# A change to a kernel

A Trainium2 kernel in raw Bass. Each change is traced through the code before it is run; then its result is given, and at the end why.

## The inputs

From the reference program:

~~~python
kernel_name = 'mk_prb_d1_jaxref_r8_4bef2e'
_drawn_inputs = setup_inputs
def setup_inputs(seed: int=0):
    np.random.seed(seed)
    _w = jnp.asarray
    def _L0_attn_setup():
        import jax, jax.numpy as jnp
        import numpy as np
        N_HEAD = 16
        HEAD_SIZE = 128
        EMBED = 128
        MULTI_HEAD_SIZE = HEAD_SIZE // N_HEAD
        B, S = (4, 256)
        key = jax.random.key(seed)
        k1, k2, k3, k4 = jax.random.split(key, 4)
        x = jax.random.normal(k1, (B, S, EMBED), dtype=jnp.float32)
        w_qkv = jax.random.normal(k2, (3 * HEAD_SIZE, EMBED), dtype=jnp.float32) * 0.02
        w_proj = jax.random.normal(k3, (EMBED, HEAD_SIZE), dtype=jnp.float32) * 0.02
        b_proj = jax.random.normal(k4, (EMBED,), dtype=jnp.float32) * 0.02
        return {'x': x, 'w_qkv': w_qkv, 'w_proj': w_proj, 'b_proj': b_proj}
    _L0_attn_in = _L0_attn_setup()
    def _L0_ffn_setup():
        import jax, jax.numpy as jnp
        import numpy as np
        D_IN, D_H, D_OUT = (128, 128, 128)
        D_MOE = 512
        N_EXPERTS = 8
        TOP_K = 2
        key = jax.random.key(seed)
        ks = jax.random.split(key, 10)
        s = lambda d: 1.0 / np.sqrt(d)
        x = jax.random.normal(ks[0], (2, 256, D_IN), dtype=jnp.float32)
        W_in = jax.random.normal(ks[1], (D_IN, D_H), dtype=jnp.float32) * s(D_IN)
        b_in = jnp.zeros((D_H,), jnp.float32)
        W_gate = jax.random.normal(ks[2], (D_H, N_EXPERTS), dtype=jnp.float32) * s(D_H)
        b_gate = jnp.zeros((N_EXPERTS,), jnp.float32)
        W1 = jax.random.normal(ks[3], (N_EXPERTS, D_H, D_MOE), dtype=jnp.float32) * s(D_H)
        b1 = jnp.zeros((N_EXPERTS, D_MOE), jnp.float32)
        W2 = jax.random.normal(ks[4], (N_EXPERTS, D_MOE, D_H), dtype=jnp.float32) * s(D_MOE)
        b2 = jnp.zeros((N_EXPERTS, D_H), jnp.float32)
        W_out = jax.random.normal(ks[5], (D_H, D_OUT), dtype=jnp.float32) * s(D_H)
        b_out = jnp.zeros((D_OUT,), jnp.float32)
        return {'x': x, 'W_in': W_in, 'b_in': b_in, 'W_gate': W_gate, 'b_gate': b_gate, 'W1': W1, 'b1': b1, 'W2': W2, 'b2': b2, 'W_out': W_out, 'b_out': b_out}
    _L0_ffn_in = _L0_ffn_setup()
    _d = {'L0_attn_x': _L0_attn_in['x'], 'L0_attn_w_qkv': _L0_attn_in['w_qkv'], 'L0_attn_w_proj': _L0_attn_in['w_proj'], 'L0_attn_b_proj': _L0_attn_in['b_proj'], 'L0_ffn_W_in': _L0_ffn_in['W_in'], 'L0_ffn_b_in': _L0_ffn_in['b_in'], 'L0_ffn_W_gate': _L0_ffn_in['W_gate'], 'L0_ffn_b_gate': _L0_ffn_in['b_gate'], 'L0_ffn_W1': _L0_ffn_in['W1'], 'L0_ffn_b1': _L0_ffn_in['b1'], 'L0_ffn_W2': _L0_ffn_in['W2'], 'L0_ffn_b2': _L0_ffn_in['b2'], 'L0_ffn_W_out': _L0_ffn_in['W_out'], 'L0_ffn_b_out': _L0_ffn_in['b_out']}
    _x0 = _d['L0_attn_x']
    _d['L0_attn_x'] = jax.random.normal(jax.random.fold_in(jax.random.key(seed), 1), (1, 2048, 128), dtype=_x0.dtype)
    del _x0
    return _d
def setup_inputs(seed=0):
    import zlib
    import numpy as np
    out = dict(_drawn_inputs(seed))
    spreads = {'L0_ffn_b_in': (0.0, 0.1),
     'L0_ffn_b_gate': (0.0, 0.1),
     'L0_ffn_b1': (0.0, 0.492),
     'L0_ffn_b2': (0.0, 0.356),
     'L0_ffn_b_out': (0.0, 0.1)}
    factors = {'L0_attn_w_qkv': 8.0, 'L0_attn_w_proj': 8.0, 'L0_attn_b_proj': 8.994}
    for name, (base, spread) in spreads.items():
        noise = np.random.default_rng([zlib.crc32(name.encode()), seed]).standard_normal(out[name].shape)
        drawn = base * np.exp(spread * noise) if base else spread * noise
        out[name] = jnp.asarray(drawn.astype(out[name].dtype))
    for name, factor in factors.items():
        out[name] = (out[name] * factor).astype(out[name].dtype)
    return out
~~~

## The kernel

This version passes the check below. Parts that the changes do not touch are left out, as marked.

~~~python
import concourse.bass as bass
from concourse import mybir
from contextlib import ExitStack
FP32 = mybir.dt.float32
FP32R = mybir.dt.float32r
I32 = mybir.dt.int32
U32 = mybir.dt.uint32
ALU = mybir.AluOpType
ACT = mybir.ActivationFunctionType
AX = mybir.AxisListType
def attention_moe_kernel(nc, x, w_qkv, w_proj, b_proj, w_in, b_in, w_gate, b_gate,
                         w1, b1, w2, b2, w_out, b_out, out):
    P = 128
    S, D = x.shape[1], x.shape[2]
    NT = S // P
    NE, _, DM = w1.shape
    HC = DM // P
    BK = 512
# ... lines 19 to 24 stand in the diff
    SCALE = 1.0 / float(D // HEADS) ** 0.5
    EPS = 1e-5
    LOWEST = -3.0e38
    ctx = ExitStack()
    with ctx:
        def sb(name, shape, dt=FP32):
            return ctx.enter_context(nc.sbuf_tensor(name, shape, dt))
        def sem(name):
            return ctx.enter_context(nc.semaphore(name))
# ... lines 34 to 36 left out
        xnT_hi = sb("xnT_hi", [P, S], FP32R)
        xnT_lo = sb("xnT_lo", [P, S], FP32R)
        v_hi = sb("v_hi", [P, NT, D], FP32R)
        v_lo = sb("v_lo", [P, NT, D], FP32R)
        q_hi = sb("q_hi", [P, BK], FP32R)
        q_lo = sb("q_lo", [P, BK], FP32R)
        probs = sb("probs", [P, S])
        pt_hi = sb("pt_hi", [P, 2, NT, 2 * P], FP32R)
# ... lines 45 to 50 left out
        mm_hi = sb("mm_hi", [P, D], FP32R)
        mm_lo = sb("mm_lo", [P, D], FP32R)
        vt_hi = sb("vt_hi", [P, 2, D], FP32R)
        vt_lo = sb("vt_lo", [P, 2, D], FP32R)
        gate_w = sb("gate_w", [P, 2, P], FP32R)
        wpT = sb("wpT", [P, D])
        wo_sb = sb("wo_sb", [P, D])
# ... lines 58 to 64 stand in the diff
        b1_col = sb("b1_col", [P, NE, HC])
        b2_sb = sb("b2_sb", [P, NE, D])
        stats = sb("stats", [P, NT, 6])
        mv = sb("mv", [P, NT, 2])
        veps = sb("veps", [P, NT])
        std = sb("std", [P, NT])
        rstd = sb("rstd", [P, NT])
        newton = sb("newton", [P, NT])
        nmr = sb("nmr", [P, NT])
# ... lines 74 to 82 left out
        both = sb("both", [P, NT, NE])
# ... lines 84 to 105 left out
        xgT_hi = sb("xgT_hi", [P, BK], FP32R)
        xgT_lo = sb("xgT_lo", [P, BK], FP32R)
# ... lines 108 to 114 left out
        t_rows = w2_sb[:, S:2 * S].rearrange("p (j d) -> p j d", d=D)
# ... lines 116 to 120 left out
        moeT = w2_sb[:, S:2 * S]
        midT = oT_all[:, NT // 2:NT, :].rearrange("p (b c) n -> p b c n", b=2)
        b1_rows = mid[0:NE * HC, 0, 0:P]
        def raw(ap):
            return ap.bitcast(FP32)
        ps_s = ctx.enter_context(nc.psum_tensor("ps_s", [P, NR, BK], FP32))
        ps_t = ctx.enter_context(nc.psum_tensor("ps_t", [P, 2, BK], FP32))
# ... lines 128 to 134 stand in the diff
            pT_done pt_hi_ready pt_lo_ready pv_done oT_copied
            route_link gap_ready e2_ready both_ready prefix_done slots_ready experts_ready scattered
            w1_split w2_loaded xn_act_ready ln_bias_ready w1_hi_ready
            xg_loaded xgT_done xgT_hi_ready xgT_lo_ready l1_done l1_copied midT_done midT_ready
            y_done y_ready combined moe_link moeT_done moeT_ready
# ... lines 140 to 145 left out
        def expert_of(eng, first, n):
            _, values = nc.values_load_multi_w_load_instructions(
                texp[0:1, bass.ds(first, n)], engines=[eng.engine], min_val=0, max_val=NE - 1,
                skip_runtime_bounds_check_because="a count of experts that is clamped to the last one")
            return list(values)
# ... lines 151 to 161 stand in the diff
            xv = x.rearrange("o (p j) e -> p (o j) e", p=P)
# ... lines 163 to 177 stand in the diff
            sp.dma_start(w2v[:, 0:NE // 2], w2_src[:, 0:NE // 2]).then_inc(Z["w2_loaded"], 16)
            xg_src = slots_in.rearrange("(t p) d -> p t d", p=P)
            y_dst = slots_out.rearrange("(t p) d -> p t d", p=P)
            def load_xg(b):
                sp.dma_start(xg[:, :, :], xg_src[:, bass.ds(b * TB, TB), :]).then_inc(Z["xg_loaded"], 16)
            def store_y(b, h):
                sp.wait_ge(Z["y_ready"], b * TB + (2 * h + 2))
                sp.dma_start(y_dst[:, bass.ds(b * TB + 2 * h, 2), :], y_sb[:, 2 * h:2 * h + 2, :]).then_inc(s_y[h], 16)
            sp.wait_ge(Z["scattered"], 16 * TOPK * NT)
            sp.wait_ge(Z["w1_split"], NE)
# ... lines 188 to 191 left out
            with sp.Fori(0, MB - 2) as b:
                store_y(b, 0)
                sp.wait_ge(Z["xgT_done"], b + 2)
# ... lines 195 to 200 left out
            for r in range(NR):
                sp.wait_ge(Z["out_added"], r + 1)
                sp.dma_start(ov[:, TB * r:TB * (r + 1), :], x_sb[:, TB * r:TB * (r + 1), :]).then_inc(Z["stored"], 16)
# ... lines 204 to 212 stand in the diff
                      allow_small_or_imprecise_dtypes=True).then_inc(Z["consts"], 1)
            pool.iota(thr[:, :], pattern=[[P, NT]], base=0, channel_multiplier=0,
# ... lines 215 to 227 stand in the diff
                pool.wait_ge(Z["w1_hi_ready"], e + 1)
                pool.tensor_tensor(w1_lo[:, e, :], w1_raw[:, e % 2, :], raw(w1_hi[:, e, :]),
                                   ALU.subtract).then_inc(Z["w1_split"], 1)
            pool.wait_ge(Z["zeroed"], 32)
            pool.wait_ge(Z["slots_ready"], 1)
            pool.wait_ge(Z["rows_ready"], NT // 2)
            for j in range(NT):
# ... lines 235 to 241 stand in the diff
            pool.wait_ge(Z["x_biased"], 1)
            pool.tensor_tensor(x_sb[:, :, :], x_sb[:, :, :], bsum[:, 0:1, :].to_broadcast([P, NT, D]),
                               ALU.add).then_inc(Z["x_biased"], 1)
            for h in range(2):
                pool.wait_ge(s_y[h], 16 * MB)
            pool.wait_ge(Z["y_done"], MT)
# ... lines 248 to 255 left out
        def _(act):
            act.preload_act_table(ACT.Sqrt)
            wv_ = w_qkv.rearrange("(t p) e -> p t e", p=P)
            act.dma_start(w_raw[:, 0:3, :], wv_).then_inc(Z["w_loaded"], 16)
            act.dma_start(w_raw[:, 3, :], w_proj).then_inc(Z["w_loaded"], 16)
            act.dma_start(w_raw[:, 4, :], w_in).then_inc(Z["w_loaded"], 16)
            act.dma_start(wo_sb[:, :], w_out).then_inc(Z["w_loaded"], 16)
            act.dma_start(wg_sb[:, :], w_gate).then_inc(Z["w_loaded"], 16)
            act.dma_start(bin_col[:, :], b_in.rearrange("(p a) -> p a", a=1)).then_inc(Z["w_loaded"], 16)
            act.dma_start(b1_rows, b1.rearrange("e (c p) -> (e c) p", p=P)).then_inc(Z["w_loaded"], 16)
            def rows(v, n):
# ... lines 267 to 279 stand in the diff
            act.activation(vt_hi[:, 1, :], w_raw[:, 4, :], ACT.Copy).then_inc(Z["w_hi_ready"], 1)
            act.activation(mm_hi[:, :], ps_m[:, 0:D], ACT.Copy).then_inc(Z["w_hi_ready"], 1)
            act.activation(b1_col[:, :, :].rearrange("p e c -> p (e c)"), ps_m[:, 3 * D:3 * D + NE * HC],
                           ACT.Copy).then_inc(Z["w_hi_ready"], 1)
            def normalise(r):
                if r >= 2:
                    act.wait_ge(Z["xT_done"], r - 1)
# ... lines 287 to 300 stand in the diff
            for r in range(NR):
# ... lines 302 to 323 stand in the diff
                    if tr:
                        if b == 0 and (c - 1) % 2 == 0 and not (exact(it) and i < 5):
                            act.wait_ge(Z["pv_done"], it * 2 + ((c - 1) // 2 - 1))
                        act.wait_ge(Z["pT_done"], (i - 1) * NR + (b + 1))
                        act.activation(pt_hi[:, (c - 1) // 2 % 2, TB * b:TB * (b + 1), P * ((c - 1) % 2):P * ((c - 1) % 2 + 1)],
                                       ps_t[:, b % 2, :].rearrange("k (c q) -> k c q", q=P),
                                       ACT.Copy).then_inc(Z["pt_hi_ready"], 1)
                    if scores:
                        if b == 0:
                            act.wait_ge(Z["neg_max_ready"], i + 1)
                        act.activation(probs[:, BK * b:BK * (b + 1)], ps_s[:, b, :], ACT.Exp,
                                       bias=neg_max[:, c % 2:c % 2 + 1],
                                       accum_out=sums[:, bass.ds(i * NR + b, 1)]).then_inc(Z["exp_done"], 1)
                    if between[b]:
                        between[b]()
            def copy_o(g):
# ... lines 340 to 353 stand in the diff
            step(0, 5)
            step(0, 6, between=(None, None, lambda: xgT_split(0), None))
            copy_o(1)
            def moe_relu(b, u, e):
# ... lines 358 to 361 left out
                for c in range(HC):
                    act.activation(midT[:, (u - 1) % 2, c, :], ps_t[:, (u - 1) % 2, P * c:P * (c + 1)], ACT.Relu,
                                   bias=b1_col[:, bass.ds(e, 1), c]).then_inc(Z["midT_ready"], 1)
# ... lines 365 to 376 left out
            def attention_group(it):
# ... lines 378 to 382 left out
                step(it, 6)
                copy_o(it * 2 + 1)
            with act.Fori(1, NR - 1) as it:
                attention_group(it)
            step(NR - 1, 3)
            step(NR - 1, 4, scores=False)
# ... lines 389 to 395 stand in the diff
            count = {"ln": 0, "route": 0, "sums": 0}
            def link(key, inst):
                count[key] += 1
# ... lines 399 to 429 stand in the diff
                for j in range(TB * r, TB * r + 2):
# ... lines 431 to 441 stand in the diff
            dve.tensor_tensor(mm_lo[:, :], ps_m[:, 0:D], raw(mm_hi[:, :]), ALU.subtract).then_inc(Z["w_lo_ready"], 1)
            for r in range(NR):
# ... lines 444 to 467 stand in the diff
                    for b in range(NR):
                        dve.wait_ge(Z["scores_done"], i * NR + (b + 1))
                        dve.tensor_reduce(bank_max[:, c % 2, b:b + 1], ps_s[:, b, :], AX.X, ALU.max).then_inc(Z["part_max"], 1)
                        if early[b]:
                            early[b]()
                    dve.wait_ge(Z["part_max"], (i + 1) * NR)
                    dve.tensor_reduce(neg_max[:, c % 2:c % 2 + 1], bank_max[:, c % 2, :], AX.X, ALU.max,
                                      negate=True).then_inc(Z["neg_max_ready"], 1)
                for b in range(NR):
                    if tr:
                        G = (c - 1) // 2 % 2
                        at = (slice(None), G, slice(TB * b, TB * (b + 1)), slice(P * ((c - 1) % 2), P * ((c - 1) % 2 + 1)))
                        dve.wait_ge(Z["pt_hi_ready"], (i - 1) * NR + (b + 1))
                        dve.tensor_tensor(pt_lo[at], ps_t[:, b % 2, :].rearrange("k (c q) -> k c q", q=P),
                                          raw(pt_hi[at]), ALU.subtract).then_inc(Z["pt_lo_ready"], 1)
                    if between[b]:
                        between[b]()
            def bc_e(t):
                return t[:, :].unsqueeze(2).to_broadcast([P, NT, NE])
            def route(make, *at, **how):
                if count["route"]:
                    dve.wait_ge(Z["route_link"], count["route"])
                make(*at, **how).then_inc(Z["route_link"], 1)
                count["route"] += 1
            desc_b = desc[:, :].unsqueeze(1).to_broadcast([P, NT, NE])
            every = (slice(None),) * 3
            def pick_first(one):
                route(dve.tensor_tensor, eq[every], eq[every], desc_b, ALU.mult)
                route(dve.tensor_reduce, pick[:, :], eq[every], AX.X, ALU.max)
# ... lines 497 to 503 stand in the diff
                route(dve.tensor_reduce, top1[:, :], lg[every], AX.X, ALU.max)
            def route_first():
                route(dve.tensor_tensor, eq[every], lg[every], bc_e(top1), ALU.is_equal)
                pick_first(one1)
            def route_second():
# ... lines 509 to 512 left out
                dve.tensor_tensor(gap[:, :], top2[:, :], top1[:, :], ALU.subtract).then_inc(Z["gap_ready"], 1)
            def route_both():
# ... lines 515 to 518 left out
            def route_counts():
# ... lines 520 to 525 left out
            def route_tiles():
# ... lines 527 to 531 left out
            def route_bases():
# ... lines 533 to 537 left out
            def route_slots():
# ... lines 539 to 546 left out
            def route_experts():
                route(dve.tensor_tensor, cmp[every], tile_no[:, :].unsqueeze(2).to_broadcast([P, MT, NE]),
                      tiles_c[:, :].unsqueeze(1).to_broadcast([P, MT, NE]), ALU.is_ge)
                route(dve.tensor_reduce, texp_f[:, :], cmp[every], AX.X, ALU.add)
                dve.wait_ge(Z["route_link"], count["route"])
                dve.tensor_scalar(texp[:, :], texp_f[:, :], float(NE - 1), None, ALU.min).then_inc(Z["experts_ready"], 1)
            def route_gates():
                dve.wait_ge(Z["e2_ready"], 1)
# ... lines 555 to 565 stand in the diff
            step(0, 5)
            step(0, 6, between=(None, None, lambda: xgT_low(0), None))
            def l1_copy(b, u):
# ... lines 569 to 572 left out
                dve.tensor_copy(mid[:, u % 2, :], ps_s[:, u % 2, :]).then_inc(Z["l1_copied"], 1)
# ... lines 574 to 611 left out
            with dve.Fori(1, NR - 1) as it:
                for n in range(TB):
                    j = it * ZB + (2 * n - ZB)
                    step(it, 3 + n, early=(None, None, None, (lambda: q_low(it + 2)) if n == 0 else None),
                         between=(None, None, lambda: weigh(j, 2 * n, it - 1), lambda: combine(j, 2 * n)))
# ... lines 617 to 625 left out
            for r in range(NR):
# ... lines 627 to 629 left out
                dve.tensor_tensor(o_sb[:, r % 2, :, :], ps_t[:, r % 2, :].rearrange("q (j d) -> q j d", d=D),
                                  rinv[:, TB * r:TB * (r + 1)].unsqueeze(2).to_broadcast([P, TB, D]),
                                  ALU.mult).then_inc(Z["o_ready"], 1)
# ... lines 633 to 636 left out
        def _(pe):
            def product(dst, lhs, rhs, start=True, stop=True):
                (lh, ll), (rh, rl) = lhs, rhs
                pe.matmul(dst, lh, rh, start=start, stop=False)
                pe.matmul(dst, lh, rl, start=False, stop=False)
# ... lines 642 to 648 stand in the diff
            pe.transpose(ps_m[:, 3 * D:3 * D + NE * HC], b1_rows, ident[0:NE * HC, 0:NE * HC])
            pe.transpose(ps_m[:, D:2 * D], w_raw[:, 2, :], ident[:, :]).then_inc(Z["wT_done"], 1)
            pe.transpose(ps_o[:, 0:D], w_raw[:, 3, :], ident[:, :])
            pe.wait_ge(Z["winT_ready"], 1)
            pe.matmul(ps_o[:, D:D + NE], winT, wg_sb[:, :], start=True, stop=True)
            pe.matmul(ps_o[:, D + NE:D + 2 * NE], bin_col[:, 0:1].to_broadcast([P, P]), wg_sb[:, :],
                      start=True, stop=True).then_inc(Z["gate_done"], 1)
            def xn_transpose(r):
                pe.wait_ge(Z["xn_ready"], 2 * (r + 1))
                pe.wait_ge(Z["xn_act_ready"], 2 * (r + 1))
# ... lines 659 to 685 stand in the diff
                    pe.wait_ge(Z["xgT_lo_ready"], b)
# ... lines 687 to 693 stand in the diff
                        pe.wait_ge(Z["q_lo_ready"], it + (c // TB + 1))
                    for b in range(NR):
                        if not (exact(it) and i < 1):
# ... lines 697 to 704 stand in the diff
                half = (c - 3) % 2
                for b in range(NR):
                    if halfway is not None and b == NR // 2:
                        halfway()
                    if tr:
                        if not scores:
                            pe.wait_ge(Z["exp_done"], (i - 1) * NR + (b + 1))
                        if not (exact(it) and i == 1 and b < 2):
                            pe.wait_ge(Z["pt_lo_ready"], (i - 1) * NR + (b - 1))
                        for k in range(TB):
                            at = BK * b + P * k
                            last = pe.transpose(ps_t[:, b % 2, P * k:P * (k + 1)], probs[:, at:at + P], ident[:, :])
                        last.then_inc(Z["pT_done"], 1)
                    if pv:
                        if b == 0 and half == 0:
                            pe.wait_ge(Z["pt_lo_ready"], (g + 1) * (2 * NR))
                            if not (exact(it) and it == 0 and c < 5):
                                pe.wait_ge(Z["oT_copied"], g)
                        G = (c - 3) // 2 % 2
                        for k in range(2):
                            ch = half * (NT // 2) + 2 * b + k
                            last = product(ps_o[:, 0:2 * P], (v_hi[:, ch, :], v_lo[:, ch, :]),
# ... lines 727 to 742 stand in the diff
            step(0, 4)
            step(0, 5)
            step(0, 6, halfway=lambda: xg_transpose(0))
            def layer1(b, u, experts):
                e = experts[u]
                if u == 0:
                    pe.wait_ge(Z["xgT_lo_ready"], b + 1)
                at = slice(P * u, P * (u + 1))
                w1e = [t[:, bass.ds(e, 1), :].rearrange("p a h -> p (a h)") for t in (w1_hi, w1_lo)]
                product(ps_s[:, u % 2, :], (xgT_hi[:, at], xgT_lo[:, at]), w1e).then_inc(Z["l1_done"], 1)
            def mid_transpose(b, u):
                i = b * TB + u
                pe.wait_ge(Z["l1_copied"], i)
                for k in range(HC):
                    last = pe.transpose(ps_t[:, (u - 1) % 2, P * k:P * (k + 1)], mid[:, (u - 1) % 2, P * k:P * (k + 1)], ident[:, :])
                last.then_inc(Z["midT_done"], 1)
            def layer2(b, u, e):
# ... lines 760 to 763 left out
                for k in range(HC):
                    last = pe.matmul(ps_s[:, 2 + u % 2, 0:D], midT[:, u % 2, k, :],
# ... lines 766 to 803 left out
            for r in range(NR):
                pe.wait_ge(Z["exp_done"], NT * NR)
                for k in range(TB):
                    last = pe.transpose(ps_s[:, r, P * k:P * (k + 1)], moe[:, TB * r + k, :], ident[:, :])
# ... lines 808 to 812 left out
            def o_transpose(r):
                if r >= 2:
                    pe.wait_ge(Z["o_ready"], r - 1)
                for k in range(TB):
                    last = pe.transpose(ps_t[:, r % 2, P * k:P * (k + 1)], oT_all[:, TB * r + k, :], ident[:, :])
# ... lines 818 to 820 left out
            for r in range(NR):
                for k in range(TB):
# ... lines 823 to 826 left out
                    last = pe.matmul(dst, o_sb[:, r % 2, k, :], wpT[:, :], start=False, stop=True)
# ... lines 828 to 851 left out
~~~

## The check

Each version is built for the chip and then run in the instruction-level simulator with its race detector on. The run must end, and the outputs must be finite and agree with the reference within bounds. A version can fail by a data race, a semaphore race, a deadlock, NaN or inf, wrong values, a read of memory that it has not written, or a refusal by the build. The simulator fills memory that was never written with NaN and refuses most reads of bytes that still belong to an earlier tile.

## Change 1, to the kernel above

~~~diff
--- before.py
+++ after.py
@@ -19,6 +19,7 @@
     NR = S // BK
     TB = BK // P
     TOPK = 2
+    WARM = 14
     MT = -(-(TOPK * NT + NE - 1) // TB) * TB
     MB = MT // TB
     HEADS = 16
@@ -58,7 +59,7 @@
         ident = sb("ident", [P, P])
         tri = sb("tri", [P, P])
         ones = sb("ones", [P, P])
-        bsum = sb("bsum", [P, 3, D])
+        bsum = sb("bsum", [P, 2, D])
         bin_col = sb("bin_col", [P, 1])
         wg_sb = sb("wg_sb", [P, NE])
         bg_sb = sb("bg_sb", [P, NE])
@@ -128,7 +129,7 @@
         ps_o = ctx.enter_context(nc.psum_tensor("ps_o", [P, BK], FP32))
         ps_m = ctx.enter_context(nc.psum_tensor("ps_m", [P, BK], FP32))
         Z = {n: sem(n) for n in """
-            w_loaded b_loaded consts zero_ready zeroed ln_link ln_std_in std_ready ln_ready xn_ready
+            w_loaded b_loaded consts ones_ready zero_ready zeroed ln_link ln_std_in std_ready ln_ready xn_ready
             xT_done xT_hi xT_lo wT_done w_hi_ready w_lo_ready winT_ready gate_done gate_ready x_biased
             vt_done v_hi_ready v_lo_ready rows_ready logits_done
             q_done q_hi_ready q_lo_ready scores_done part_max neg_max_ready exp_done
@@ -151,11 +152,11 @@
         def exact(it):
             return isinstance(it, int)
         def vt_bank(n):
-            return ps_s[:, n % NR, :].rearrange("p (j t d) -> p j t d", j=2, t=2)
-        def moeT_view(r):
-            return moeT.rearrange("d (j p) -> d p j", p=P)[:, 32 * r:32 * (r + 1), :]
-        def moeT_bank(r):
-            return ps_s[:, r, :].rearrange("d (p j) -> d p j", j=NT)
+            return ps_t[:, n % 2, :].rearrange("p (j t d) -> p j t d", j=2, t=2)
+        PG = P // NR
+        def q_view(t):
+            return t[:, :].rearrange("e (p j) -> e j p", j=NT)
+        q_psum = ps_m[:, :].rearrange("e (j p) -> e j p", j=NT)
         block = ctx.enter_context(nc.Block())
         @block.sync
         def _(sp):
@@ -163,15 +164,15 @@
             for r in range(NR):
                 sp.dma_start(x_sb[:, TB * r:TB * (r + 1), :], xv[:, TB * r:TB * (r + 1), :]).then_inc(s_x[r], 16)
             sp.wait_ge(Z["w_loaded"], 16 * 7)
-            zero = pt_hi[:, 0, :, :].rearrange("p a b -> p (a b)").bitcast(FP32)
+            zero = pt_hi[:, 1, :, :].rearrange("p a b -> p (a b)").bitcast(FP32)
             zv = slots_in.rearrange("(b p r) d -> b p (r d)", p=P, b=2)
             for e in range(NE):
                 if e >= 2:
                     sp.wait_ge(Z["w1_split"], e - 1)
                 sp.dma_start(w1_raw[:, e % 2, :], w1[e]).then_inc(s_w1[e % 2], 16)
-                if e in (NE // 2, NE // 2 + 2):
+                if e in (NE // 2 - 1, NE // 2 + 1):
                     sp.wait_ge(Z["zero_ready"], 1)
-                    sp.dma_start(zv[e // 2 - NE // 4], zero[:, 0:MT // 2 * D]).then_inc(Z["zeroed"], 16)
+                    sp.dma_start(zv[e // 2 - 1], zero[:, 0:MT // 2 * D]).then_inc(Z["zeroed"], 16)
             w2_src = w2.rearrange("e (c p) d -> p e c d", p=P)
             sp.wait_ge(Z["w_lo_ready"], 2)
             sp.wait_ge(Z["gate_done"], 1)
@@ -204,9 +205,7 @@
             sp.wait_ge(Z["stored"], 16 * NR)
         @block.gpsimd
         def _(pool):
-            pool.memset(raw(pt_hi[:, 0, :, :]), 0.0).then_inc(Z["zero_ready"], 1)
             pool.memset(ident[:, :], 0.0).then_inc(Z["consts"], 1)
-            pool.memset(ones[:, :], 1.0).then_inc(Z["consts"], 1)
             pool.memset(first_tile[:, :, :], 1.0).then_inc(Z["consts"], 1)
             pool.memset(raw(gate_w[:, :, :]), 0.0).then_inc(Z["consts"], 1)
             pool.iota(desc[:, :], pattern=[[-1, NE]], base=NE, channel_multiplier=0,
@@ -215,13 +214,15 @@
                       allow_small_or_imprecise_dtypes=True).then_inc(Z["consts"], 1)
             pool.iota(tile_no[:, :], pattern=[[1, MT]], base=0, channel_multiplier=0,
                       allow_small_or_imprecise_dtypes=True).then_inc(Z["consts"], 1)
-            pool.wait_ge(Z["consts"], 7)
+            pool.wait_ge(Z["consts"], 6)
+            pool.wait_ge(Z["ones_ready"], 1)
             pool.affine_select(out=ident[:, :], in_=ident[:, :], compare_op=ALU.not_equal, fill=1.0,
                                base=0, pattern=[[-1, P]], channel_multiplier=1).then_inc(Z["consts"], 1)
             pool.affine_select(out=tri[:, :], in_=ones[:, :], compare_op=ALU.is_gt, fill=0.0,
                                base=0, pattern=[[1, P]], channel_multiplier=-1).then_inc(Z["consts"], 1)
             pool.affine_select(out=first_tile[:, :, :], in_=first_tile[:, :, :], compare_op=ALU.is_gt, fill=0.0,
                                base=0, pattern=[[0, NE], [1, NT]], channel_multiplier=0).then_inc(Z["consts"], 1)
+            pool.memset(raw(pt_hi[:, 1, :, :]), 0.0).then_inc(Z["zero_ready"], 1)
             for e in range(NE):
                 pool.wait_ge(s_w1[e % 2], 16 * (e // 2 + 1))
                 pool.tensor_copy(w1_hi[:, e, :], w1_raw[:, e % 2, :]).then_inc(Z["w1_hi_ready"], 1)
@@ -235,7 +236,7 @@
                 for s in (slot1, slot2):
                     pool.indirect_dma_start(out=slots_in, out_offset=bass.IndirectOffsetOnAxis(ap=s[:, j:j + 1], axis=0),
                                             in_=t_rows[:, j, :], in_offset=None).then_inc(Z["scattered"], 16)
-            pool.wait_ge(Z["b_loaded"], 16 * 5)
+            pool.wait_ge(Z["b_loaded"], 16 * 4)
             pool.wait_ge(Z["xn_ready"], NT // 2)
             pool.wait_ge(Z["xn_act_ready"], NT // 2)
             pool.tensor_tensor(bsum[:, 0, :], bsum[:, 0, :], bsum[:, 1, :], ALU.add).then_inc(Z["x_biased"], 1)
@@ -267,13 +268,13 @@
                 return v.rearrange("(a n) -> a n", a=1).to_broadcast([P, n])
             act.dma_start(bsum[:, 0, :], rows(b_proj, D)).then_inc(Z["b_loaded"], 16)
             act.dma_start(bsum[:, 1, :], rows(b_out, D)).then_inc(Z["b_loaded"], 16)
-            act.dma_start(bsum[:, 2, :], rows(b_in, D)).then_inc(Z["b_loaded"], 16)
             act.dma_start(bg_sb[:, :], rows(b_gate, NE)).then_inc(Z["b_loaded"], 16)
             act.dma_start(b2_sb[:, :, :].rearrange("p e d -> p (e d)"),
                           b2.rearrange("(a e) d -> a (e d)", a=1).to_broadcast([P, NE * D])).then_inc(Z["b_loaded"], 16)
-            act.wait_ge(Z["ln_std_in"], 1)
-            act.activation(std[:, :], veps[:, :], ACT.Sqrt).then_inc(Z["std_ready"], 1)
-            act.preload_act_table(ACT.Exp)
+            for h in range(2):
+                at = slice(NT // 2 * h, NT // 2 * (h + 1))
+                act.wait_ge(Z["ln_std_in"], h + 1)
+                act.activation(std[:, at], veps[:, at], ACT.Sqrt).then_inc(Z["std_ready"], 1)
             act.wait_ge(Z["wT_done"], 1)
             act.activation(winT, ps_m[:, 2 * D:3 * D], ACT.Copy).then_inc(Z["winT_ready"], 1)
             act.activation(vt_hi[:, 0, :], ps_m[:, D:2 * D], ACT.Copy).then_inc(Z["w_hi_ready"], 1)
@@ -287,14 +288,16 @@
                 for j in range(TB * r + 2, TB * (r + 1)):
                     act.activation(xn[:, r % 2, j % TB, :], x_sb[:, j, :], ACT.Identity, bias=nmr[:, j:j + 1],
                                    scale=rstd[:, j:j + 1]).then_inc(Z["xn_act_ready"], 1)
-            xh = xnT_hi[:, :].rearrange("e (p j) -> e j p", j=NT)
             def xT_high(r):
                 act.wait_ge(Z["xT_done"], r + 1)
-                act.activation(xh[:, TB * r:TB * (r + 1), :], ps_s[:, r, :].rearrange("e (j p) -> e j p", p=P),
-                               ACT.Copy).then_inc(Z["xT_hi"], 1)
-            def v_high(n):
+                act.activation(xnT_hi[:, BK * r:BK * (r + 1)], ps_s[:, r, :], ACT.Copy).then_inc(Z["xT_hi"], 1)
+            def vt_high(n):
                 act.wait_ge(Z["vt_done"], n + 1)
                 act.activation(v_hi[:, 2 * n:2 * n + 2, :], vt_bank(n)[:, :, 0, :], ACT.Copy).then_inc(Z["v_hi_ready"], 1)
+                act.activation(t_rows[:, 2 * n:2 * n + 2, :], vt_bank(n)[:, :, 1, :], ACT.Copy).then_inc(Z["rows_ready"], 1)
+            def q_split(n):
+                act.wait_ge(Z["q_done"], n)
+                act.activation(q_view(q_hi), q_psum, ACT.Copy, scale=SCALE).then_inc(Z["q_hi_ready"], 1)
             act.wait_ge(Z["ln_bias_ready"], 1)
             normalise(0)
             normalise(1)
@@ -302,22 +305,23 @@
                 xT_high(r)
                 if r == 0:
                     act.wait_ge(Z["gate_done"], 1)
-                    act.wait_ge(Z["consts"], 10)
+                    act.wait_ge(Z["consts"], 9)
                     act.activation(gate_w[:, :, 0:NE], ps_o[:, D:D + NE].unsqueeze(1).to_broadcast([P, 2, NE]),
                                    ACT.Copy).then_inc(Z["gate_ready"], 1)
                     act.activation(wpT[:, :], ps_o[:, 0:D], ACT.Copy).then_inc(Z["gate_ready"], 1)
+                    act.wait_ge(Z["ln_bias_ready"], 2)
                 if r + 2 < NR:
                     normalise(r + 2)
-            for n in range(NT // 2):
-                v_high(n)
-            def q_split(n):
-                act.wait_ge(Z["q_done"], n)
-                act.activation(q_hi[:, :], ps_m[:, :], ACT.Copy, scale=SCALE).then_inc(Z["q_hi_ready"], 1)
+                if r >= 1:
+                    vt_high(r - 1)
+            q_split(1)
+            act.preload_act_table(ACT.Exp)
+            vt_high(3)
             def xgT_split(b):
                 act.wait_ge(Z["xgT_done"], b + 1)
                 if not (exact(b) and b < 1):
                     act.wait_ge(Z["l1_done"], b * TB)
-                act.activation(xgT_hi[:, :], ps_m[:, :], ACT.Copy).then_inc(Z["xgT_hi_ready"], 1)
+                act.activation(xgT_hi[:, :], ps_m[:, :], ACT.Identity, bias=bin_col[:, 0:1]).then_inc(Z["xgT_hi_ready"], 1)
             def step(it, c, scores=True, tr=True, between=(None,) * NR):
                 i = it * TB + c
                 for b in range(NR):
@@ -340,14 +344,15 @@
                 act.wait_ge(Z["pv_done"], g + 1)
                 act.activation(oT_all[:, bass.ds(g * 2, 2), :], ps_o[:, 0:2 * P].rearrange("p (a b) -> p a b", a=2),
                                ACT.Copy).then_inc(Z["oT_copied"], 1)
-            q_split(1)
-            act.wait_ge(Z["zeroed"], 32)
-            step(0, 0, tr=False)
+            vt_high(4)
+            vt_high(5)
+            step(0, 0, tr=False, between=(lambda: vt_high(6), lambda: vt_high(7), None, None))
+            step(0, 1)
             act.wait_ge(Z["gap_ready"], 1)
             act.activation(e2[:, :], gap[:, :], ACT.Exp).then_inc(Z["e2_ready"], 1)
-            step(0, 1)
             step(0, 2)
             q_split(2)
+            act.wait_ge(Z["zeroed"], 32)
             step(0, 3)
             step(0, 4)
             copy_o(0)
@@ -389,7 +394,7 @@
             copy_o(NT // 2 - 2)
             for r in range(NR):
                 act.wait_ge(Z["moeT_done"], r + 1)
-                act.activation(moeT_view(r), moeT_bank(r), ACT.Copy).then_inc(Z["moeT_ready"], 1)
+                act.activation(moeT[:, BK * r:BK * (r + 1)], ps_s[:, r, :], ACT.Copy).then_inc(Z["moeT_ready"], 1)
             copy_o(NT // 2 - 1)
         @block.vector
         def _(dve):
@@ -399,31 +404,30 @@
                 s = Z[key + "_link"]
                 inst.then_inc(s, 1)
                 dve.wait_ge(s, count[key])
-            for r in range(NR):
+            dve.memset(ones[:, :], 1.0).then_inc(Z["ones_ready"], 1)
+            def ln_stats(r):
                 dve.wait_ge(s_x[r], 16)
                 for j in range(TB * r, TB * (r + 1)):
                     dve.bn_stats(stats[:, j, :], x_sb[:, j, :]).then_inc(Z["ln_link"], 1)
-                if r > 0:
-                    dve.wait_ge(Z["ln_link"], TB * r)
-                    for j in range(TB * (r - 1), TB * r):
-                        dve.bn_aggr(mv[:, j, :], stats[:, j, :])
-            count["ln"] = NT
-            dve.wait_ge(Z["ln_link"], NT)
-            for j in range(NT - TB, NT):
-                last = dve.bn_aggr(mv[:, j, :], stats[:, j, :])
-            link("ln", last)
-            link("ln", dve.tensor_scalar(veps[:, :], mv[:, :, 1], EPS, None, ALU.add))
-            dve.tensor_scalar(newton[:, :], veps[:, :], -0.5, None, ALU.mult).then_inc(Z["ln_std_in"], 1)
-            dve.wait_ge(Z["std_ready"], 1)
-            link("ln", dve.reciprocal(rstd[:, :], std[:, :]))
-            link("ln", dve.tensor_tensor(nmr[:, :], rstd[:, :], rstd[:, :], ALU.mult))
-            link("ln", dve.tensor_tensor(newton[:, :], newton[:, :], nmr[:, :], ALU.mult))
-            link("ln", dve.scalar_tensor_tensor(out=rstd[:, :], in0=newton[:, :], scalar=1.5, in1=rstd[:, :],
-                                                op0=ALU.add, op1=ALU.mult))
-            dve.scalar_tensor_tensor(out=nmr[:, :], in0=mv[:, :, 0], scalar=-1.0, in1=rstd[:, :],
-                                     op0=ALU.mult, op1=ALU.mult).then_inc(Z["ln_bias_ready"], 1)
-            xh = raw(xnT_hi[:, :]).rearrange("e (p j) -> e j p", j=NT)
-            xl = xnT_lo[:, :].rearrange("e (p j) -> e j p", j=NT)
+                    count["ln"] += 1
+            def ln_aggregate(h):
+                dve.wait_ge(Z["ln_link"], count["ln"])
+                for j in range(NT // 2 * h, NT // 2 * (h + 1)):
+                    last = dve.bn_aggr(mv[:, j, :], stats[:, j, :])
+                at = slice(NT // 2 * h, NT // 2 * (h + 1))
+                link("ln", last)
+                link("ln", dve.tensor_scalar(veps[:, at], mv[:, at, 1], EPS, None, ALU.add))
+                dve.tensor_scalar(newton[:, at], veps[:, at], -0.5, None, ALU.mult).then_inc(Z["ln_std_in"], 1)
+            def ln_scale(h):
+                at = slice(NT // 2 * h, NT // 2 * (h + 1))
+                dve.wait_ge(Z["std_ready"], h + 1)
+                link("ln", dve.reciprocal(rstd[:, at], std[:, at]))
+                link("ln", dve.tensor_tensor(nmr[:, at], rstd[:, at], rstd[:, at], ALU.mult))
+                link("ln", dve.tensor_tensor(newton[:, at], newton[:, at], nmr[:, at], ALU.mult))
+                link("ln", dve.scalar_tensor_tensor(out=rstd[:, at], in0=newton[:, at], scalar=1.5, in1=rstd[:, at],
+                                                    op0=ALU.add, op1=ALU.mult))
+                dve.scalar_tensor_tensor(out=nmr[:, at], in0=mv[:, at, 0], scalar=-1.0, in1=rstd[:, at],
+                                         op0=ALU.mult, op1=ALU.mult).then_inc(Z["ln_bias_ready"], 1)
             def normalise(r):
                 if r >= 2:
                     dve.wait_ge(Z["xT_done"], r - 1)
@@ -431,11 +435,27 @@
                     dve.tensor_scalar(xn[:, r % 2, j % TB, :], x_sb[:, j, :], mv[:, j, 0:1], rstd[:, j:j + 1],
                                       ALU.subtract, ALU.mult).then_inc(Z["xn_ready"], 1)
             def xT_low(r):
+                at = slice(BK * r, BK * (r + 1))
                 dve.wait_ge(Z["xT_hi"], r + 1)
-                dve.tensor_tensor(xl[:, TB * r:TB * (r + 1), :], ps_s[:, r, :].rearrange("e (j p) -> e j p", p=P),
-                                  xh[:, TB * r:TB * (r + 1), :], ALU.subtract).then_inc(Z["xT_lo"], 1)
+                dve.tensor_tensor(xnT_lo[:, at], ps_s[:, r, :], raw(xnT_hi[:, at]), ALU.subtract).then_inc(Z["xT_lo"], 1)
+            def v_low(n):
+                dve.wait_ge(Z["v_hi_ready"], n + 1)
+                dve.tensor_tensor(v_lo[:, 2 * n:2 * n + 2, :], vt_bank(n)[:, :, 0, :], raw(v_hi[:, 2 * n:2 * n + 2, :]),
+                                  ALU.subtract).then_inc(Z["v_lo_ready"], 1)
+            def q_low(n):
+                dve.wait_ge(Z["q_hi_ready"], n)
+                dve.scalar_tensor_tensor(out=q_view(q_lo), in0=q_psum, scalar=SCALE, in1=raw(q_view(q_hi)),
+                                         op0=ALU.mult, op1=ALU.subtract).then_inc(Z["q_lo_ready"], 1)
+            ln_stats(0)
+            ln_stats(1)
+            ln_aggregate(0)
+            ln_stats(2)
+            ln_scale(0)
             normalise(0)
             normalise(1)
+            ln_stats(3)
+            ln_aggregate(1)
+            ln_scale(1)
             dve.wait_ge(Z["w_hi_ready"], 4)
             dve.tensor_tensor(vt_lo[:, 0, :], ps_m[:, D:2 * D], raw(vt_hi[:, 0, :]), ALU.subtract)
             dve.tensor_tensor(vt_lo[:, 1, :], w_raw[:, 4, :], raw(vt_hi[:, 1, :]), ALU.subtract).then_inc(Z["w_lo_ready"], 1)
@@ -444,24 +464,17 @@
                 xT_low(r)
                 if r == 0:
                     dve.wait_ge(Z["gate_ready"], 2)
-                    dve.wait_ge(Z["b_loaded"], 16 * 5)
+                    dve.wait_ge(Z["b_loaded"], 16 * 4)
                     dve.tensor_tensor(gate_w[:, 0, NE:2 * NE], ps_o[:, D:D + NE], raw(gate_w[:, 0, 0:NE]), ALU.subtract)
                     dve.tensor_tensor(gate_b[:, :], ps_o[:, D + NE:D + 2 * NE], bg_sb[:, :], ALU.add).then_inc(Z["w_lo_ready"], 1)
                 if r + 2 < NR:
                     normalise(r + 2)
-            for n in range(NT // 2):
-                dve.wait_ge(Z["v_hi_ready"], n + 1)
-                dve.tensor_tensor(v_lo[:, 2 * n:2 * n + 2, :], vt_bank(n)[:, :, 0, :], raw(v_hi[:, 2 * n:2 * n + 2, :]),
-                                  ALU.subtract).then_inc(Z["v_lo_ready"], 1)
-                dve.tensor_tensor(t_rows[:, 2 * n:2 * n + 2, :], vt_bank(n)[:, :, 1, :],
-                                  bsum[:, 2:3, :].to_broadcast([P, 2, D]), ALU.add).then_inc(Z["rows_ready"], 1)
-            def q_low(n):
-                dve.wait_ge(Z["q_hi_ready"], n)
-                dve.scalar_tensor_tensor(out=q_lo[:, :], in0=ps_m[:, :], scalar=SCALE, in1=raw(q_hi[:, :]),
-                                         op0=ALU.mult, op1=ALU.subtract).then_inc(Z["q_lo_ready"], 1)
+                if r >= 1:
+                    v_low(r - 1)
             def xgT_low(b):
                 dve.wait_ge(Z["xgT_hi_ready"], b + 1)
-                dve.tensor_tensor(xgT_lo[:, :], ps_m[:, :], raw(xgT_hi[:, :]), ALU.subtract).then_inc(Z["xgT_lo_ready"], 1)
+                dve.scalar_tensor_tensor(out=xgT_lo[:, :], in0=ps_m[:, :], scalar=bin_col[:, 0:1], in1=raw(xgT_hi[:, :]),
+                                         op0=ALU.add, op1=ALU.subtract).then_inc(Z["xgT_lo_ready"], 1)
             def step(it, c, scores=True, tr=True, early=(None,) * NR, between=(None,) * NR):
                 i = it * TB + c
                 if scores:
@@ -497,7 +510,7 @@
                 route(dve.tensor_tensor, one[every], eq[every], bc_e(pick), ALU.is_equal)
             def route_logits():
                 dve.wait_ge(Z["logits_done"], 1)
-                dve.wait_ge(Z["consts"], 10)
+                dve.wait_ge(Z["consts"], 9)
                 parts = ps_o[:, 0:2 * NT * NE].rearrange("p (j t e) -> p j t e", t=2, e=NE)
                 route(dve.tensor_tensor, lg[every], parts[:, :, 1, :], gate_b[:, :].unsqueeze(1).to_broadcast([P, NT, NE]), ALU.add)
                 route(dve.tensor_tensor, lg[every], parts[:, :, 0, :], lg[every], ALU.add)
@@ -555,11 +568,15 @@
                 route(dve.tensor_scalar, den[:, :], e2[:, :], 1.0, None, ALU.add)
                 route(dve.reciprocal, gate1[:, :], den[:, :])
                 route(dve.tensor_tensor, gate2[:, :], e2[:, :], gate1[:, :], ALU.mult)
+            def v_lows(*ns):
+                for n in ns:
+                    v_low(n)
             q_low(1)
+            v_low(3)
             route_logits()
-            route_first()
-            step(0, 0, tr=False, between=(route_second, route_both, None, None))
-            step(0, 1, early=(None, None, None, route_counts), between=(route_tiles, route_bases, route_slots, None))
+            step(0, 0, tr=False, early=(route_first, None, None, None),
+                 between=(lambda: v_lows(4, 5), route_second, lambda: v_lows(6, 7), route_both))
+            step(0, 1, early=(route_counts, route_tiles, route_bases, route_slots))
             step(0, 2, between=(route_experts, route_gates, None, None))
             step(0, 3, early=(None, None, None, lambda: q_low(2)))
             step(0, 4)
@@ -642,7 +659,10 @@
                 return pe.matmul(dst, ll, rh, start=False, stop=stop)
             def xnT(cols):
                 return xnT_hi[:, cols], xnT_lo[:, cols]
-            pe.wait_ge(Z["consts"], 10)
+            pe.wait_ge(Z["ones_ready"], 1)
+            for k in range(WARM):
+                pe.matmul(ps_o[:, 0:P], ones[:, :], ones[:, :], start=True, stop=True)
+            pe.wait_ge(Z["consts"], 9)
             pe.wait_ge(Z["w_loaded"], 16 * 7)
             pe.transpose(ps_m[:, 2 * D:3 * D], w_raw[:, 4, :], ident[:, :])
             pe.matmul(ps_m[:, 0:D], w_raw[:, 0, :], w_raw[:, 1, :], start=True, stop=True)
@@ -659,27 +679,40 @@
                 for j in range(TB):
                     last = pe.transpose(ps_s[:, r, P * j:P * (j + 1)], xn[:, r % 2, j, :], ident[:, :])
                 last.then_inc(Z["xT_done"], 1)
-            for r in range(NR):
-                xn_transpose(r)
-            pe.wait_ge(Z["xT_lo"], NR)
-            pe.wait_ge(Z["w_lo_ready"], 3)
-            for n in range(NT // 2):
-                if n >= NR:
-                    pe.wait_ge(Z["v_lo_ready"], n - NR + 1)
-                    pe.wait_ge(Z["rows_ready"], n - NR + 1)
-                for k in range(2):
-                    j = 2 * n + k
+            def logits(r):
+                pe.wait_ge(Z["xT_lo"], r + 1)
+                for j in range(TB * r, TB * (r + 1)):
                     xh, xl = xnT(slice(P * j, P * (j + 1)))
-                    last = product(vt_bank(n)[:, k, :, :].rearrange("p t d -> p (t d)"), (xh, xl),
-                                   [t[:, :, :].rearrange("p t d -> p (t d)") for t in (vt_hi, vt_lo)])
-                    if k == 1:
-                        last.then_inc(Z["vt_done"], 1)
                     g = slice(2 * NE * j, 2 * NE * j + P)
                     pe.matmul(ps_o[:, g], xh, gate_w[:, 0, :], start=True, stop=False)
                     last = pe.matmul(ps_o[:, g], xl, gate_w[:, 1, :], start=False, stop=True)
-            last.then_inc(Z["logits_done"], 1)
+                return last
+            def values(n):
+                if n >= 2:
+                    pe.wait_ge(Z["v_lo_ready"], n - 1)
+                    pe.wait_ge(Z["rows_ready"], n - 1)
+                for k in range(2):
+                    j = 2 * n + k
+                    last = product(vt_bank(n)[:, k, :, :].rearrange("p t d -> p (t d)"), xnT(slice(P * j, P * (j + 1))),
+                                   [t[:, :, :].rearrange("p t d -> p (t d)") for t in (vt_hi, vt_lo)])
+                last.then_inc(Z["vt_done"], 1)
             def q_project(it):
-                product(ps_m[:, :], (mm_hi[:, :], mm_lo[:, :]), xnT(bass.ds(it * BK, BK))).then_inc(Z["q_done"], 1)
+                x4 = [t[:, :].rearrange("e (j p) -> e j p", p=P)[:, :, bass.ds(it * PG, PG)] for t in (xnT_hi, xnT_lo)]
+                product(q_psum, (mm_hi[:, :], mm_lo[:, :]), x4).then_inc(Z["q_done"], 1)
+            xn_transpose(0)
+            xn_transpose(1)
+            pe.wait_ge(Z["w_lo_ready"], 3)
+            logits(0)
+            values(0)
+            xn_transpose(2)
+            logits(1)
+            values(1)
+            xn_transpose(3)
+            logits(2)
+            values(2)
+            logits(3).then_inc(Z["logits_done"], 1)
+            q_project(0)
+            values(3)
             def xg_transpose(b):
                 pe.wait_ge(Z["xg_loaded"], (b + 1) * 16)
                 if not (exact(b) and b == 0):
@@ -687,7 +720,7 @@
                 for k in range(TB):
                     last = pe.transpose(ps_m[:, P * k:P * (k + 1)], xg[:, k, :], ident[:, :])
                 last.then_inc(Z["xgT_done"], 1)
-            def step(it, c, scores=True, tr=True, pv=True, q_next=None, then=None, halfway=None):
+            def step(it, c, scores=True, tr=True, pv=True, q_next=None, halfway=None):
                 i = it * TB + c
                 if scores:
                     if c % TB == 0:
@@ -697,8 +730,6 @@
                             pe.wait_ge(Z["exp_done"], (i - 1) * NR + (b + 1))
                         product(ps_s[:, b, :], (q_hi[:, P * (c % TB):P * (c % TB + 1)], q_lo[:, P * (c % TB):P * (c % TB + 1)]),
                                 xnT(slice(BK * b, BK * (b + 1)))).then_inc(Z["scores_done"], 1)
-                if then is not None:
-                    then()
                 if q_next is not None:
                     q_project(q_next)
                 g = it * 2 + ((c - 3) // 2)
@@ -727,16 +758,18 @@
                                            (pt_hi[:, G, ch, :], pt_lo[:, G, ch, :]), start=(ch == 0), stop=(ch == NT - 1))
                         if ch == NT - 1:
                             last.then_inc(Z["pv_done"], 1)
-            q_project(0)
-            pe.wait_ge(Z["v_lo_ready"], NT // 2)
-            pe.wait_ge(Z["rows_ready"], NT // 2)
-            step(0, 0, tr=False, pv=False)
             def prefix():
                 pe.wait_ge(Z["both_ready"], 1)
                 flat = both[:, :, :].rearrange("p j e -> p (j e)")
                 pe.matmul(ps_o[:, BK // 4:BK // 4 + NT * NE], tri[:, :], flat, start=True, stop=True)
                 pe.matmul(ps_o[:, BK // 2:BK // 2 + NT * NE], ones[:, :], flat, start=True, stop=True).then_inc(Z["prefix_done"], 1)
-            step(0, 1, pv=False, then=prefix)
+            step(0, 0, tr=False, pv=False)
+            for n in range(NR, NT // 2):
+                values(n)
+            prefix()
+            pe.wait_ge(Z["v_lo_ready"], NT // 2)
+            pe.wait_ge(Z["rows_ready"], NT // 2)
+            step(0, 1, pv=False)
             step(0, 2, pv=False)
             pe.wait_ge(Z["slots_ready"], 1)
             step(0, 3, q_next=1)
~~~

### Trace

1. Hunks in order.
- `WARM = 14`; `bsum` goes from 3 to 2 rows; new semaphore `ones_ready`.
- `vt_bank` moves from `ps_s` (4 banks) to `ps_t` (2 banks). `moeT_view` and `moeT_bank` go; `q_view`, `q_psum` and `PG` come.
- SP: the zero source becomes `pt_hi[:, 1]`, and the zero DMAs go out at e = 3 and 5.
- Pool: one `consts` memset goes, and the zero memset moves after the selects. `b_loaded` totals fall to 4.
- ACT: two half Sqrts, plain `xT_high`, `vt_high` (also `t_rows`), `q_split` through `q_view`, `bin_col` added in `xgT_split`, the `zeroed` wait later, and a plain moeT copy.
- DVE: `ones` memset, layernorm in halves, `v_low`, new routing slots.
- PE: warm-up matmuls into `ps_o`, split `logits` and `values`, strided `q_project`, `prefix` after `values`.

2. Constants: S=2048, NT=16, NR=4, BK=512, TB=4, NE=8, MT=40, PG=32. The `consts` increments before the selects were 7. Without `ones` they are 6, and three selects make 9. All printed waits say 6 or 9. `b_loaded` now has four DMAs, b_proj, b_out, b_gate and b2, which matches 16*4.

3. Who writes `ones` before Pool's tri select and the PE warm-up? DVE's memset increments `ones_ready`, and both readers wait for 1. The warm-up writes `ps_o[:, 0:128]`. The later `pe.transpose(ps_o[:, 0:D], ...)` is on PE, whose matmuls, by the Trainium skill's TensorE page, complete in program order.

4. Zero source: one half of `pt_hi` holds 16*256=4096 words against 20*128=2560 read. The indices are 3//2-1=0 and 5//2-1=1. Can ACT overwrite it early? Steps c=1,2 use G=0; c=3 is the first G=1, and `act.wait_ge(Z["zeroed"], 32)` precedes `step(0, 3)`. Pool issues the zero memset before its w1 loop, so SP's wait at e=3 is met while w1_split is 2.

5. Layernorm: stats(0),(1) give ln_link 8, and aggregate(0) waits 8 and links 9, 10. Stats(2) gives 14, scale(0) links 15 to 18, stats(3) gives 22, and aggregate(1) waits 22. `newton` of half h is finished when `std_ready` h+1 arrives, because ACT waited for `ln_std_in` h+1. Half 0 is tiles 0 to 7, exactly groups r=0,1. ACT waits `ln_bias_ready` 2 before `normalise(2)`. ACT's second Sqrt needs only s_x[3] and DVE work that asks nothing more of ACT than std_ready 1, so no cycle forms.

6. Token order. `xnT` columns are now j*128+p, which stands for token 16p+j. Keys and values share that order, so softmax and PV are unaffected. `q_project(it)` takes p in 32it to 32it+31 for all 16 j, and writes (j p). `q_view` stores at p*16+j, which is token 512it + p*16+j locally, the earlier query order. Routing, `t_rows` and `moe` are now in tile order. The old moeT copy converted token order to tile order; `moeT[:, BK*r:BK*(r+1)]` copied straight is already tile order. The strided moving operand is [128,16,32] into one 512-column bank.

7. b_in: the rows lose it, and `xgT` has features on partitions, so `bias=bin_col[:, 0:1]` adds the same value. The low part is (ps_m + bin) - hi, consistent. `bin_col` was loaded under `w_loaded`, which PE waits for before `wT_done`, and ACT follows that. DVE follows ACT's w_hi_ready. The logits receive b_in through `gate_b` as before. Unused slots differ, but only selected slots are meant for the combine, whose gather lines are left out.

8. PE start-up order: T0, T1, logits(0), values(0), T2, logits(1), values(1), T3, logits(2), values(2), logits(3), q0, values(3). T2 needs group 2 normalised. Both engines do that in their r=0 trip, and of `xT_done` they need only 1. T3 needs normalise(3), placed before `vt_high(0)` and `v_low(0)`. logits(3) waits xT_lo 4, which also frees `ps_s` for `step(0, 0)`. q0 overwrites `ps_m` after w_lo_ready 3, so mm_lo and all ACT reads there are over.

9. Two-bank reuse: values(n) waits v_lo_ready and rows_ready n-1, exactly the readers of n-2. For n=6 it needs 5, met by `v_low(4)` in DVE's step-0 between[0] and by ACT's `vt_high(4)` before step 0. For n=7 it needs 6, met likewise. ACT's vt_high(6),(7) follow exp banks 0 and 1; their scores precede values(4) on PE. No cycle. Before PE's step 1 transposes into `ps_t`, it waits for 8 on both semaphores.

10. Routing: `route_both` comes at between[3] of step 0, PE's `prefix` follows values(7), and `route_counts` comes in step 1. PE issues prefix before step 1's scores. `gap_ready` comes from step 0, ACT makes e2 after step 1, and `route_gates` waits for it in step 2. The logits are consumed before both_ready, so prefix does not overwrite live `ps_o`. Each `logits` group starts at column 16j in ascending j. Later padded columns overwrite only unused ones, and the two matmuls of a tile are adjacent, so accumulation bits stay correct.

11. Is one PSUM bank read by two engines at once? ACT issues `v_hi` (increment v_hi_ready), then `t_rows` from the same bank. DVE's `v_low(n)` waits only `v_hi_ready` n+1 and reads the t=0 half while ACT reads the t=1 half. No semaphore orders these two reads. Formerly both second reads were on DVE. The PSUM page of the Trainium skill counts reads against reads in one bank and quadrant as a collision on silicon. Both accesses are reads, at disjoint columns, so the bytes cannot change through ordering. Whether the simulator reports a read pair is not shown by the code. This remains open, the one real exposure.

12. `rows_ready` and `v_lo_ready` each have one incrementing engine. The scatter waits rows_ready 8, which covers ACT's new writer. `preload_act_table(ACT.Exp)` follows the Sqrts, and before it only Copy and Identity run. The Trainium skill states that cheap functions such as copy and identity are in every set.

13. Weighing: counts, ordering, permutations and bank reuse close. The riskiest new access is ACT's `t_rows` read of `vt_bank(n)` beside DVE's `v_low`. Against overwriting by PE it is closed by `pe.wait_ge(Z["rows_ready"], n - 1)`; against the other read nothing closes it. If read pairs are flagged, a bank conflict comes first. Otherwise a pass is expected, and since neither access writes, the pass is slightly more likely.

Verdict before the run: it passes the check (chance of passing: 62 in 100).

### Result

The version failed with a data race.

~~~text
PsumBankConflict: PSUM bank conflict (core 0): DVE READ(ps_t) and the earlier Activation READ(ps_t) both use PSUM bank 4, partitions 0-31, and nothing orders them: the earlier instruction is Activation instruction #32 and engine DVE is only synchronized with Activation instructions through #31.
Prior Instruction I-442 : ACT Activation out=[dt.float32@w2_sb_set+2048:[[4096, 128], [1, 256]]] in=[dt.float32@ps_t_set+128:[[1024, 128], [256, 2], [1, 128]], 0, 1, 0] func=ActivationFunctionType.Copy  update:S[rows_ready]++1
Current Instruction I-1331 : DVE TensorTensor wait:S[v_hi_ready]>=1 out=[dt.float32r@v_lo_set:[[2048, 128], [1, 256]]] in=[dt.float32@ps_t_set:[[1024, 128], [256, 2], [1, 128]], dt.float32@v_hi_set:[[2048, 128], [1, 256]]] op=AluOpType.subtract  update:S[v_lo_ready]++1
~~~

## Trying a fix

Step 11 found it: Activation #32, I-442, is `vt_high`'s `t_rows` read of `ps_t` bank 4, while DVE's I-1331 in `v_low` waits only `v_hi_ready`>=1, covering Activation through #31. `v_low` must also wait for `rows_ready`; its one body covers all eight groups.

~~~diff
--- before.py
+++ after.py
@@ -441,4 +441,5 @@
             def v_low(n):
                 dve.wait_ge(Z["v_hi_ready"], n + 1)
+                dve.wait_ge(Z["rows_ready"], n + 1)
                 dve.tensor_tensor(v_lo[:, 2 * n:2 * n + 2, :], vt_bank(n)[:, :, 0, :], raw(v_hi[:, 2 * n:2 * n + 2, :]),
                                   ALU.subtract).then_inc(Z["v_lo_ready"], 1)
~~~

Both Activation reads now finish before `v_low(n)`. Activation returns to that bank for group n+2 only after `values(n + 2)` has waited for `v_lo_ready` n+1. No cycle is added: `t_rows` directly follows the `v_hi` read and waits for nothing from DVE. Counts and space are unchanged. The remaining risk is a fault this conflict hid, likely in left-out aliases of `w2_sb` or in strided views; a pass remains more likely. Chance of passing: 76 in 100.

The patched version passed the check.

The run confirms that the added wait closes the reported conflict and that no further fault shows in the check; the patched version was not run on a chip. The patch cures the fault: PE's `values(n)` already holds off the next reuse of each bank. It gives up only the overlap of the `t_rows` copy with `v_low` on one bank. The forecast's risk in left-out aliases of `w2_sb` was a guess, and no such fault appeared.

## Why change 1 failed

The rule that decides the case is in the message and in the Trainium skill's PSUM page: two engines on one bank and quadrant need an order, reads against reads included. Before the change, both reads after `v_hi_ready` were DVE's and followed in its queue. That page measured ScalarE-read with VectorE-read, disjoint columns too, raising `PSUM_COLLISION` with mostly wrong data. A chip is therefore exposed to harm whenever the two reads overlap; this kernel on a chip was not run.

The trace in hindsight. Step 11 found the exact pair and the missing order, then left it open: "Whether the simulator reports a read pair is not shown by the code." Step 13 turned that into a likely pass because "neither access writes". The PSUM page says that colliding reads return wrong data, so "the bytes cannot change through ordering" was false for the values read. The printed code gave a further sign: `xT_high` and `xT_low`, and `q_split` and `q_low`, each place DVE's read behind ACT's read of the same bank. Before the change, ACT read the bank only once for each group; the patched version restores that order with the second read still on ACT.

Step 10 says that later padded columns "overwrite only unused ones". Each `logits` matmul writes 128 columns from `2 * NE * j`, so it also covers the columns of later tiles. The result stands only because j ascends and every later tile rewrites its own.

To carry over. When a second PSUM read of a bank moves to another engine, check that the partner's wait covers the last access to that bank, not the first. Two engines' reads at disjoint columns of one bank and quadrant count as a conflict when nothing orders them.
